# A change to a kernel

A Trainium2 kernel in raw Bass. Each change is traced through the code before it is run; then its result is given, and at the end why.

## The inputs

From the reference program:

~~~python
kernel_name = 'mk_decoder_preln_d1_seqx_r4_d7a339'
~~~

The reference program's inputs, by name, type and shape:

~~~text
x: float32 [8, 256, 512]
ctx_2048: float32 [8, 256, 512]
L0_attn_q_w: float32 [512, 512]
L0_attn_q_b: float32 [512]
L0_attn_k_w: float32 [512, 512]
L0_attn_k_b: float32 [512]
L0_attn_v_w: float32 [512, 512]
L0_attn_v_b: float32 [512]
L0_attn_o_w: float32 [512, 512]
L0_attn_o_b: float32 [512]
L0_xattn_ssm_kernel: float32 [32, 512]
L0_xattn_D: float32 [32]
L0_ffn_gate_weight: float32 [16, 512]
L0_ffn_expert_bias: float32 [16]
L0_ffn_gate_proj: float32 [16, 256, 512]
L0_ffn_up_proj: float32 [16, 256, 512]
L0_ffn_down_proj: float32 [16, 512, 256]
L0_ffn_shared_gate: float32 [256, 512]
L0_ffn_shared_up: float32 [256, 512]
L0_ffn_shared_down: float32 [512, 256]
~~~

## The kernel

This version passes the check below. Parts that the changes do not touch are left out, as marked.

~~~python
from contextlib import ExitStack
import numpy as np
import concourse.bass as bass
from concourse import mybir
F32 = mybir.dt.float32
F32R = mybir.dt.float32r
I32 = mybir.dt.int32
U32 = mybir.dt.uint32
ALU = mybir.AluOpType
ACT = mybir.ActivationFunctionType
AX_X = mybir.AxisListType.X
AX_XY = mybir.AxisListType.XY
P = 128
B, S, D = 8, 256, 512
NT = B * S // P
TPB = S // P
DC = D // P
HEADS, HD = 16, 32
CH, CD = 32, 8
NPAIR = CD * (CD + 1) // 2
GPD = P // HD
NE, I_FF = 16, 256
IC = I_FF // P
TOPK = 4
SLOT_T = 4
SLOT = SLOT_T * P
NSLOT = B * S * TOPK // SLOT + NE - 1
NFULL = B * S * TOPK // SLOT
NROW = NSLOT * SLOT
NCOL = NROW // P
# ... lines 31 to 36 left out
YGAP = 64
def decoder_program(nc, x, ctx2, qwT, kwT, vwT, owT, q_b, k_b, v_b, o_b, ssm, dskip, gateT, ebias,
                    gu_w, dn_w, c_ident, c_block, c_head, c_lt4, c_tri, c_free, c_slotk,
                    c_tok, out):
    with ExitStack() as ctx:
        def sb(name, shape, dt=F32):
            return ctx.enter_context(nc.sbuf_tensor(name, shape, dt))
        def sem(name):
            return ctx.enter_context(nc.semaphore(name))
# ... lines 46 to 51 left out
        PS = ctx.enter_context(nc.psum_tensor("PS", [P, 8, 512], F32))
        X = sb("X", [P, NT, D])
        ident = sb("ident", [P, P])
# ... lines 55 to 58 left out
        qER = sb("qER", [P, 2, DC, S])
# ... lines 60 to 70 left out
        WH = sb1("WH", [P, 4, DC, D], F32R)
        WL = sb1("WL", [P, 4, DC, D], F32R)
# ... lines 73 to 92 left out
        KV = sb1("KV", [P, DC, P + GPD])
# ... lines 94 to 109 left out
        w_hi = sem("w_hi")
        w_lo = sem("w_lo")
# ... lines 112 to 133 left out
        def wait_apart(eng, semaphore, value):
            if eng.engine not in passed:
                passed[eng.engine] = sem(f"passed_{len(passed)}")
            eng.wait_ge(semaphore, value)
            eng.sem_inc(passed[eng.engine], 1)
# ... lines 139 to 143 left out
        def products(pool, i, k):
# ... lines 145 to 149 left out
            nc.gpsimd.tensor_tensor(o[:, :, 0:4 * CD].rearrange("p a (s j) -> p a s j", s=4),
                                    a[:, :, 0:CD].unsqueeze(2).broadcast_to([P, LB, 4, CD]), shifted,
                                    ALU.mult).then_inc(prod_done[k], 1)
            nc.gpsimd.tensor_tensor(o[:, :, 4 * CD:], a[:, :, 0:4], a[:, :, 4:8], ALU.mult).then_inc(prod_done[k], 1)
# ... lines 154 to 157 left out
        def convolve(pe, i, k, chunks=range(DC)):
# ... lines 159 to 161 left out
            for c in chunks:
                for m in range(c + 1):
                    mm = pe.matmul(PS[:, DC * k + c].rearrange("p (b n) -> p b n", n=YGAP)[:, :, 0:NPAIR],
                                   Tz[k][:, (c - m) * P:(c - m + 1) * P], prod[k][:, m], start=(m == 0), stop=(m == c))
                mm.then_inc(conv_ps[k], 1)
        @block_.sync
        def _(sp):
# ... lines 169 to 173 left out
            sp.dma_start(ident[:], c_ident).then_inc(x_in[0], 16)
# ... lines 175 to 205 left out
        def rstd(pool, ln, b):
            wait_apart(pool, mvs[ln], TPB * (b + 1))
            nc.gpsimd.tensor_scalar(ve[ln][:], mv[ln][:, :, 1], LN_EPS, None, ALU.add).then_inc(ves[ln], 1)
# ... lines 209 to 211 left out
        def _(pool):
# ... lines 213 to 217 left out
            pool.wait_ge(w_hi, 2)
            nc.gpsimd.tensor_tensor(WL[:, 1], wstage[:, 1], WH[:, 1].bitcast(F32), ALU.subtract).then_inc(ko_lo, 1)
            rstd(pool, 0, 1)
            pool.wait_ge(w_hi, 4)
            nc.gpsimd.tensor_tensor(WL[:, 3], wstage[:, 3], WH[:, 3].bitcast(F32), ALU.subtract).then_inc(ko_lo, 1)
            pool.wait_ge(ssm_in, 32)
            nc.gpsimd.tensor_tensor(kpad[:, P - 1:P], kpad[:, P - 1:P], dsk[:], ALU.add).then_inc(kpad_done, 1)
# ... lines 225 to 235 left out
        def _(act):
            def split_hi(i):
                act.wait_ge(w_in[i], 16)
                act.activation(WH[:, i], wstage[:, i], ACT.Copy).then_inc(w_hi, 1)
# ... lines 240 to 289 left out
        def _(dve):
# ... lines 291 to 300 left out
            def ln_norm(ln, b):
                dve.wait_ge(rss[ln], b + 1)
                dve.wait_ge(trs[ln], TPB * b)
                for t in range(TPB):
                    dve.tensor_scalar(xn[ln][:, t], X[:, TPB * b + t], mv[ln][:, t, 0:1], rs[ln][:, t:t + 1],
                                      ALU.subtract, ALU.mult).then_inc(xns[ln], 1)
            def x_lo(b):
                for t in range(TPB):
                    dve.wait_ge(xT_hi, TPB * b + t + 1)
                    dve.tensor_tensor(xTl[:, :, t * P:(t + 1) * P], PS[:, 6 + t].rearrange("p (c n) -> p c n", c=DC),
                                      xTh[:, :, t * P:(t + 1) * P].bitcast(F32), ALU.subtract).then_inc(xT_lo, 1)
            def qp(b):
                dve.wait_ge(q_act, (DC + 1) * (b + 1))
                dve.tensor_tensor(qpT[:], qE[:], qR[:], ALU.add).then_inc(qp_done, 1)
            def k_bias(b):
                for t in range(TPB):
                    dve.wait_ge(k_ps, TPB * b + t + 1)
                    dve.tensor_tensor(kt[:, t], PS[:, t], kb[:], ALU.add).then_inc(kt_done, 1)
# ... lines 319 to 321 left out
            def k_phi(b):
                for t in range(TPB):
                    dve.wait_ge(k_act, TPB * b + t + 1)
                    dve.scalar_tensor_tensor(out=kp[:, t], in0=kt[:, t], scalar=0.0, in1=kE[:, t], op0=ALU.max,
                                             op1=ALU.add).then_inc(kp_done, 1)
            def v_bias(b):
                for t in range(TPB):
                    dve.wait_ge(v_ps, TPB * b + t + 1)
                    dve.tensor_tensor(v1[:, t, :, 0:P], PS[:, 2 + t].rearrange("p (c n) -> p c n", c=DC),
                                      vb[:].rearrange("p (c n) -> p c n", c=DC), ALU.add).then_inc(v_done, 1)
            def kv_mask(b):
                dve.wait_ge(kv_ps, b + 1)
                for h in range(2):
                    ps = PS[:, 4 + h, 0:2 * (P + 1)].rearrange("p (c n) -> p c n", c=2)
                    dve.tensor_tensor(KV[:, 2 * h:2 * h + 2, 0:P], ps[:, :, 0:P],
                                      block[:].unsqueeze(1).broadcast_to([P, 2, P]), ALU.mult).then_inc(kv_done, 1)
                    dve.tensor_tensor(KV[:, 2 * h:2 * h + 2, P:], ps[:, :, P:P + 1].broadcast_to([P, 2, GPD]),
                                      headm[:].unsqueeze(1).broadcast_to([P, 2, GPD]), ALU.mult).then_inc(kv_done, 1)
            def att_norm(b):
                dve.wait_ge(att_ps, TPB * (b + 1))
                dve.tensor_scalar(dn[:].rearrange("p (k c h) -> p k c h", k=2 * TPB, c=2),
                                  PS[:, 0:2 * TPB, 0:2 * (P + GPD)].rearrange("p k (c n) -> p k c n", c=2)[:, :, :, P:],
                                  ATT_EPS, None, ALU.add).then_inc(dn_done, 1)
# ... lines 345 to 347 left out
                for k in range(2 * TPB):
                    half = at[:].rearrange("p t (k n) -> p (t k) n", k=2)[:, k]
                    dve.tensor_tensor(half.rearrange("p (c h n) -> p c h n", c=2, n=HD),
# ... lines 351 to 353 left out
                                      .broadcast_to([P, 2, GPD, HD]), ALU.mult).then_inc(at_done, 1)
            def a_lo(b):
                for t in range(TPB):
                    dve.wait_ge(aT_hi, TPB * b + t + 1)
                    dve.tensor_tensor(aTl[:, :, t * P:(t + 1) * P], PS[:, 6 + t].rearrange("p (c n) -> p c n", c=DC),
                                      aTh[:, :, t * P:(t + 1) * P].bitcast(F32), ALU.subtract).then_inc(aT_lo, 1)
            def x_add(b):
                for t in range(TPB):
                    dve.wait_ge(o_ps, TPB * b + t + 1)
                    dve.tensor_tensor(xo[:, t], PS[:, 6 + t], ob[:], ALU.add).then_inc(xo_done, 1)
                for t in range(TPB):
                    dve.wait_ge(xo_done, TPB * b + t + 1)
                    dve.tensor_tensor(X[:, TPB * b + t], X[:, TPB * b + t], xo[:, t], ALU.add).then_inc(x1_done, 1)
# ... lines 367 to 391 left out
            def w_lo_part(i):
                dve.wait_ge(w_hi, i + 1)
                dve.tensor_tensor(WL[:, i], wstage[:, i], WH[:, i].bitcast(F32), ALU.subtract).then_inc(w_lo, 1)
# ... lines 395 to 397 left out
            dve.tensor_scalar(nqb[:], qb[:], -1.0, None, ALU.mult).then_inc(nqb_done, 1)
# ... lines 399 to 410 left out
        def _(pe):
# ... lines 412 to 421 left out
            def qproj(b):
# ... lines 423 to 425 left out
                for c in range(DC):
                    o = PS[:, 4 + c // 2, (c % 2) * S:(c % 2 + 1) * S]
                    for hc in range(DC):
                        w = (0, hc, slice(c * P, (c + 1) * P))
                        mm = three_pass(pe, o, WH[(slice(None),) + w], WL[(slice(None),) + w], xTh[:, hc], xTl[:, hc],
                                        hc == 0, hc == DC - 1)
                    mm.then_inc(q_ps, 1)
            def token_proj(i, srch, srcl, bank, done):
                for t in range(TPB):
                    for c in range(DC):
                        ts = slice(t * P, (t + 1) * P)
                        mm = three_pass(pe, PS[:, bank + t], srch[:, c, ts], srcl[:, c, ts], WH[:, i, c], WL[:, i, c],
                                        c == 0, c == DC - 1)
                    mm.then_inc(done, 1)
# ... lines 440 to 451 left out
            def kv(b):
# ... lines 453 to 455 left out
                for c in range(DC):
                    o = PS[:, 4 + c // 2, (c % 2) * (P + 1):(c % 2 + 1) * (P + 1)]
                    for t in range(TPB):
                        mm = pe.matmul(o, kp[:, t, c * P:(c + 1) * P], v1[:, t, c], start=(t == 0), stop=(t == TPB - 1))
                mm.then_inc(kv_ps, 1)
            def att(b):
                pe.wait_ge(kv_done, 4 * (b + 1))
                pe.wait_ge(qp_done, b + 1)
                for t in range(TPB):
                    for c in range(DC):
                        o = PS[:, 2 * t + c // 2, (c % 2) * (P + GPD):(c % 2 + 1) * (P + GPD)]
                        mm = pe.matmul(o, qpT[:, c, t * P:(t + 1) * P], KV[:, c], start=True, stop=True)
                    mm.then_inc(att_ps, 1)
            def t2(b):
                pe.wait_ge(xns[1], TPB * (b + 1))
                pe.wait_ge(xo_done, TPB * (b + 1))
                pe.wait_ge(xT_lo, TPB * (b + 3) if not isinstance(b, int) else TPB * min(b + 3, B))
                transpose_tiles(xn[1], 6, trs[1])
            def step(b, first=False, last=False):
# ... lines 475 to 482 left out
                pe.wait_ge(w_lo, 2)
# ... lines 484 to 493 left out
            pe.wait_ge(w_hi, 1)
            pe.wait_ge(w_lo, 1)
# ... lines 496 to 543 left out
        with nc.Block() as block_:
# ... lines 545 to 572 left out
            def _(pool):
# ... lines 574 to 583 left out
                nc.gpsimd.tensor_tensor(gw_hl[:, :, 1], gw[:], gw_hl[:, :, 0].bitcast(F32), ALU.subtract).then_inc(fixed_lo, 1)
# ... lines 585 to 611 left out
            def _(dve):
                def shifted_by(ap, offset, dims):
                    return bass.AP(tensor=ap.tensor, offset=ap.offset + offset, ap=[ap.ap[0], ap.ap[1]] + dims)
                def terms_ahead(i, k):
# ... lines 616 to 621 left out
                    dve.tensor_tensor(t[:, :, :, :, 0], y[:, :, 0:4 * CD].rearrange("p a (s j) -> p a s j", s=4),
                                      shifted_by(q, 0, [[1, 4], [1, CD]]), ALU.mult).then_inc(y_read[k], 1)
                    half = y[:, :, 4 * CD:NPAIR]
                    dve.tensor_tensor(t[:, :, 3, :, 1].rearrange("p a (t j) -> p a t j", t=2),
                                      half.unsqueeze(2).broadcast_to([P, LB, 2, 4]),
                                      q[:, :, 4:12].rearrange("p a (t j) -> p a t j", t=2), ALU.mult).then_inc(y_read[k], 1)
                def terms_behind(i, k):
                    y, q = Y[k][:].rearrange("p a s n -> p a (s n)"), Q2[k][:]
                    t = term[k][:].rearrange("p s a j u -> p a s j u")
                    dve.tensor_tensor(t[:, :, 0:3, :, 1], shifted_by(y, WRAP - 1, [[YROW - 1, 3], [1, CD]]),
                                      shifted_by(q, CD - 1, [[-1, 3], [1, CD]]), ALU.mult).then_inc(term_behind, 1)
                def reduce(i, k):
                    dve.wait_ge(y_read[k], 2 * (i + 1))
                    wait_apart(dve, term_behind, 2 * i + k + 1)
                    dve.tensor_reduce(QYh[:, :, bass.ds((2 * i + k) * CD, CD)], term[k][:].rearrange("p s a j u -> p a j s u"),
                                      AX_XY, ALU.add).then_inc(reduced, 1)
# ... lines 638 to 654 left out
        NG = NT // SLOT_T
        NX = 3
# ... lines 657 to 662 left out
        def xT(g, low):
            return in_halves(xT01, QYr, g, low)
        def y_shared(g):
            return in_halves(y01, QY, g, 0)
        xTh5, xTl5 = xT(0, 1), xT(1, 1)
# ... lines 668 to 671 left out
        sg5 = [sb(f"sg5{c}", [P, SLOT]) for c in range(IC)]
        hh5 = [sb(f"hh5{c}", [P, SLOT]) for c in range(IC)]
        hTh5 = sb("hTh5", [P, IC, SLOT], F32R)
        hTl5 = sb("hTl5", [P, IC, SLOT], F32R)
# ... lines 676 to 682 left out
        table_row = sb("table_row", [P, 1])
        eb = sb("eb", [P, NE])
        lt4 = sb("lt4", [P, 4, 4])
        tri = sb("tri", [P, P])
# ... lines 687 to 693 stand in the diff
        MB = sb("MB", [P, NT, NE])
        g_hi, g_lo = sb("g_hi", [P, NT * 4, 2]), sb("g_lo", [P, NT * 4, 2])
        g_a, g_b, g_c, GS = (sb(n, [P, NT * 4]) for n in ("g_a", "g_b", "g_c", "GS"))
        g_gt, g_eq = sb("g_gt", [P, NT, 4, 4]), sb("g_eq", [P, NT, 4, 4])
        V8 = sb("V8", [P, NT, 8])
        I8 = sb("I8", [P, NT, 8], U32)
# ... lines 700 to 715 stand in the diff
        LOW, HIF, TOKV = (sb(n, [P, NT, TOPK]) for n in ("LOW", "HIF", "TOKV"))
        LAST = sb("LAST", [P, 1], I32)
        SLE = xn3[2][:, 0:NSLOT * NE].rearrange("p (s e) -> p s e", e=NE)
        ESF = sb("ESF", [P, NSLOT])
        IDX = sb("IDX", [P, NCOL], U32)
        WPOS = sb("WPOS", [P, NCOL])
        ES = sb("ES", [P, NSLOT], I32)
        MORE = sb("MORE", [P, 1], I32)
        HOT = 2
        lowhot = [Tzr[k][:].rearrange("p (r n) -> p r n", r=TOPK) for k in range(HOT)]
        colhot = [C2r[k][:].rearrange("p a j -> p (a j)")[:, 0:TOPK * NCOL]
                  .rearrange("p (r n) -> p r n", r=TOPK) for k in range(HOT)]
        r_in, es_done = sem("r_in"), sem("es_done")
# ... lines 729 to 733 left out
        lg_done, score_done, chain = sem("lg_done"), sem("score_done"), sem("route_step")
        sel_done, we_done, count_ps = sem("sel_done"), sem("we_done"), sem("count_ps")
        low_hot, col_hot, hot_used, idx_ready = sem("low_hot"), sem("col_hot"), sem("hot_used"), sem("idx_ready")
        w_in5 = [sem("gate_up0_in"), sem("gate_up1_in"), sem("down_in")]
        w_hi5, w_lo5 = sem("expert_hi"), sem("expert_lo")
        idx_done, idy_done, xg_in, add_out = sem("idx_done"), sem("idy_done"), sem("xg_in"), sem("add_out")
        xT_ps5, xT_hi5, xT_lo5 = sem("xT_ps5"), sem("xT_hi5"), sem("xT_lo5")
# ... lines 741 to 746 stand in the diff
        def bank_chunks(bank):
            return PS[:, bank].rearrange("p (c n) -> p c n", c=DC)
        def tile_columns(i):
            return slice((i % SLOT_T) * P, (i % SLOT_T + 1) * P)
        def expert_part(w, part):
            return gu_part(w, part) if part < IC else w[:, DC:].rearrange("p c n -> p (c n)")
# ... lines 753 to 756 left out
        with nc.Block() as block_:
            @block_.sync
            def _(sp):
                sp.dma_start(eb[:], bass.AP(tensor=ebias.tensor, offset=0, ap=[[0, P], [1, NE]])).then_inc(r_in, 16)
                for dst, src in ((lt4, c_lt4), (tri, c_tri), (free, c_free), (slotk, c_slotk), (tok, c_tok)):
                    sp.dma_start(dst[:], src).then_inc(r_in, 16)
# ... lines 763 to 766 left out
                sp.dma_start(xs_d[0:B * S].rearrange("(t p) n -> p t n", p=P)[:, :, D:], WE[:]).then_inc(we_out, 16)
# ... lines 768 to 798 left out
                store_group(NG - 1)
# ... lines 800 to 808 left out
            def _(pool):
                def rstd3(i):
                    k = i % 4
                    wait_apart(pool, mv3s, i + 1)
                    nc.gpsimd.tensor_scalar(ve3[k][:], mv3[k][:, 1:2], LN_EPS, None, ALU.add).then_inc(ve3s, 1)
                    pool.wait_ge(ve3s, i + 1)
                    nc.gpsimd.tensor_tensor(rs3[k][:], ve3[k][:], nhalf[:, 0:1], ALU.pow).then_inc(rs3s, 1)
# ... lines 816 to 822 stand in the diff
                    nc.gpsimd.tensor_tensor(hTl5[:, c], hh5[c][:], hTh5[:, c].bitcast(F32), ALU.subtract).then_inc(h_lo5, 1)
                def gathers(s, first=False):
                    if not first:
                        wait_apart(pool, xT_ps5, DC * s)
# ... lines 827 to 833 left out
                def weights(s):
                    wait_apart(pool, xg_in, 16 * SLOT_T * (s + 1))
                    e = expert_of(pool, s)
                    nc.gpsimd.tensor_copy(WPOS[:, bass.ds(SLOT_T * s, SLOT_T)].unsqueeze(2), xg[:, :, bass.ds(e + D, 1)]
                                          ).then_inc(wpos_done, 1)
                def scatters(s, first=False):
# ... lines 840 to 843 left out
                    for t in range(SLOT_T):
                        wait_apart(pool, yo_done, SLOT_T * (s + NG) + t + 1)
                        nc.gpsimd.indirect_dma_start(out=out, out_offset=bass.IndirectOffsetOnAxis(ap=idy[:, t:t + 1], axis=0),
                                                     in_=yo[:, t], in_offset=None, compute_op=ALU.add).then_inc(add_out, 16)
                def body(s):
# ... lines 849 to 871 stand in the diff
                weights(1)
                gathers(2)
                wait_apart(pool, x3_out, 16 * NT)
                scatters(0, first=True)
                with pool.Fori(2, NFULL - 1) as s:
                    body(s)
                with pool.Fori(NFULL - 1, NSLOT - 1) as s:
                    with pool.If(s < last):
                        body(s)
# ... lines 881 to 885 left out
            def _(act):
                def norm(i):
                    k = i % 4
                    if i >= NX:
                        act.wait_ge(xs_out[i % NX], 16 * (i // NX))
                        act.wait_ge(t4_ps, i - NX + 1)
                    wait_apart(act, nb3s, i + 1)
                    act.activation(xn3[i % NX], X[:, i], ACT.Identity, scale=rs3[k][:], bias=nb3[k][:]).then_inc(xn3_done, 1)
                def x3_hi(i):
# ... lines 895 to 908 stand in the diff
                    act.activation(y_shared(g)[:, t], PS[:, 6 + t % 2], ACT.Copy).then_inc(yo_done, 1)
                def w_hi(s, part):
                    wait_apart(act, w_in5[part], 16 * (s + 1))
                    act.activation(expert_part(wh, part), expert_part(ws, part), ACT.Copy).then_inc(w_hi5, 1)
# ... lines 913 to 915 left out
                def y_out(s, t, first=False):
# ... lines 917 to 919 left out
                    act.wait_ge(y_ps5, SLOT_T * (s + NG) + t + 1)
                    act.activation(yo[:, t], PS[:, 6 + t % 2], ACT.Copy, scale=WPOS[:, bass.ds(SLOT_T * s + t, 1)]
                                   ).then_inc(yo_done, 1)
                def next_parts(s, final=False):
                    hid_hi(s + NG, 0)
                    w_hi(s, 2)
                    if not final:
                        w_hi(s + 1, 0)
                        for d in range(DC):
                            x_hi(s + 1, d)
                def body(s, final=False):
                    second = isinstance(s, int) and s == 1
                    silu(s - 1 + NG, 1)
                    hid_hi(s - 1 + NG, 1)
                    w_hi(s, 1)
                    silu(s + NG, 0)
                    for t in range(SLOT_T):
                        y_out(s - 1, t, second)
# ... lines 938 to 971 stand in the diff
                    body(s)
                with act.Fori(NFULL - 1, NSLOT - 1) as s:
                    with act.If(s < last):
                        body(s)
                body(last, final=True)
                silu(last + NG, 1)
                hid_hi(last + NG, 1)
# ... lines 979 to 981 left out
            def _(pe):
                def t3(i):
                    if i >= 2:
                        pe.wait_ge(x2_done, i - 1)
                    for c in range(DC):
                        mm = pe.transpose(PS[:, 4 + i % 2, c * P:(c + 1) * P], QY[:, c, i // TPB, (i % TPB) * P:(i % TPB + 1) * P],
                                          ident[:])
                    mm.then_inc(t3_ps, 1)
                def t4(i):
                    pe.wait_ge(xn3_done, i + 1)
                    if i >= 2:
                        pe.wait_ge(xT_lo, i - 1)
                    for c in range(DC):
                        mm = pe.transpose(PS[:, 6 + i % 2, c * P:(c + 1) * P], xn3[i % NX][:, c * P:(c + 1) * P], ident[:])
                    mm.then_inc(t4_ps, 1)
                def router(i):
                    pe.wait_ge(xT_lo, i + 1)
                    o = PS[:, 3, 2 * NE * i:2 * NE * (i + 1)]
                    for c in range(DC):
                        both = gw_hl[:, c].rearrange("p a e -> p (a e)")
                        pe.matmul(o, xT(i // SLOT_T, 0)[:, c, tile_columns(i)], both, start=(c == 0), stop=False)
                        mm = pe.matmul(o, xT(i // SLOT_T, 1)[:, c, tile_columns(i)], both, start=False, stop=(c == DC - 1))
                    mm.then_inc(rt_ps, 1)
                def gate_up5(n, c, d, xh, xl):
                    for m in range(2):
                        col = slice(m * P, (m + 1) * P)
                        mm = three_pass(pe, PS[:, 2 * c + m], gu_block(wh, c, d)[:, col], gu_block(wl, c, d)[:, col],
                                        xh[:, d], xl[:, d], d == 0, d == DC - 1)
                    if d == DC - 1:
                        mm.then_inc(gu_ps5, 1)
                def down5(n, t, first=False):
                    if t == 0:
                        pe.wait_ge(h_lo5, IC * (n + 1))
                    if not (first and t < 2):
                        pe.wait_ge(yo_done, SLOT_T * n + t - 1)
                    tok_ = slice(t * P, (t + 1) * P)
                    for c in range(IC):
                        mm = three_pass(pe, PS[:, 6 + t % 2], hTh5[:, c, tok_], hTl5[:, c, tok_], wh[:, DC + c], wl[:, DC + c],
                                        c == 0, c == IC - 1)
                    mm.then_inc(y_ps5, 1)
                def place(t):
                    p = t % HOT
                    pe.wait_ge(low_hot, t + 1)
                    pe.wait_ge(col_hot, TOPK * (t + 1))
                    for r in range(TOPK):
# ... lines 1027 to 1039 stand in the diff
                    for t in range(SLOT_T):
                        down5(g, t, first=(g == 0))
                        if placing is not None:
                            place(placing + t)
                def x_transposed(s, d):
                    if d == 0:
                        pe.wait_ge(xg_in, 16 * SLOT_T * (s + 1))
                    if not (isinstance(s, int) and s == 0 and d < 2):
                        pe.wait_ge(xT_lo5, DC * s + d - 1)
                    for t in range(SLOT_T):
                        mm = pe.transpose(PS[:, 4 + d % 2, t * P:(t + 1) * P], xg[:, t, d * P:(d + 1) * P], ident[:])
                    mm.then_inc(xT_ps5, 1)
                def slot_gate_up(s, c, d):
                    if d == 0:
                        pe.wait_ge(w_lo5, NPART * s + c + 1)
                        pe.wait_ge(hh_done5, IC * (s + NG) + c - 1)
                    if c == 0:
                        pe.wait_ge(xT_lo5, DC * s + d + 1)
                    gate_up5(s + NG, c, d, xTh5, xTl5)
                def body(s, final=False):
                    for d in range(DC):
# ... lines 1061 to 1068 stand in the diff
                            x_transposed(s + 1, d)
# ... lines 1070 to 1098 stand in the diff
                pe.wait_ge(es_done, 2)
                last = last_slot(pe)
                body(0)
                body(1)
                with pe.Fori(2, NFULL - 1) as s:
                    body(s)
                with pe.Fori(NFULL - 1, NSLOT - 1) as s:
                    with pe.If(s < last):
                        body(s)
                body(last, final=True)
                pe.wait_ge(w_lo5, NPART * (last + 1))
                for t in range(SLOT_T):
                    down5(last + NG, t)
            @block_.vector
            def _(dve):
                def x2(i):
                    dve.wait_ge(t3_ps, i + 1)
                    dve.tensor_tensor(X[:, i], X[:, i], PS[:, 4 + i % 2], ALU.add).then_inc(x2_done, 1)
# ... lines 1117 to 1122 left out
                def x3_lo(i):
                    dve.wait_ge(xT_hi, i + 1)
                    dve.tensor_tensor(xT(i // SLOT_T, 1)[:, :, tile_columns(i)], bank_chunks(6 + i % 2),
                                      xT(i // SLOT_T, 0)[:, :, tile_columns(i)].bitcast(F32), ALU.subtract).then_inc(xT_lo, 1)
# ... lines 1127 to 1133 left out
                def link(ins):
                    steps[0] += 1
                    ins.then_inc(chain, 1)
                    dve.wait_ge(chain, steps[0])
                def post(ins):
                    steps[0] += 1
                    ins.then_inc(chain, 1)
                def tt(o, a, b, op):
                    link(dve.tensor_tensor(o, a, b, op))
                def tt_post(o, a, b, op):
                    post(dve.tensor_tensor(o, a, b, op))
                def reduce(o, a):
                    link(dve.tensor_reduce(o, a, AX_X, ALU.add))
                dve.wait_ge(rt_ps, NT)
                dve.tensor_reduce(LG[:], PS[:, 3].rearrange("p (t a e) -> p t e a", t=NT, a=2), AX_X, ALU.add).then_inc(lg_done, 1)
                dve.wait_ge(r_in, 16 * 6)
# ... lines 1150 to 1164 left out
                tt(g_eq[:].rearrange("p t g h -> p t (g h)"), g_eq[:].rearrange("p t g h -> p t (g h)"),
                   lt4[:].rearrange("p g h -> p (g h)").unsqueeze(1).broadcast_to([P, NT, 16]), ALU.mult)
                tt(g_gt[:], g_gt[:], g_eq[:], ALU.add)
                reduce(g_a[:], g_gt[:].rearrange("p t g h -> p (t g) h"))
                link(dve.tensor_scalar(g_b[:], g_a[:], 1.5, None, ALU.is_lt))
                link(dve.tensor_scalar(g_c[:], g_b[:], BIG, -BIG, ALU.mult, ALU.add))
                mquad = MB[:].rearrange("p t (g k) -> p (t g) k", k=4)
                tt(mquad, quad, g_b[:].unsqueeze(2).broadcast_to([P, NT * 4, 4]), ALU.mult)
                tt(mquad, mquad, g_c[:].unsqueeze(2).broadcast_to([P, NT * 4, 4]), ALU.add)
# ... lines 1174 to 1179 left out
                    dve.max_index(I8[:, t], V8[:, t], MB[:, t]).then_inc(chain, 1)
                dve.wait_ge(chain, steps[0])
                link(dve.tensor_copy(EF[:], I8[:, :, 0:TOPK]))
                tt(OH.rearrange("p t r e -> p (t r) e"), EF[:].rearrange("p t r -> p (t r)").unsqueeze(2).broadcast_to([P, NT * TOPK, NE]),
# ... lines 1184 to 1220 stand in the diff
                post(dve.tensor_scalar(HII[:], DI[:], 7, None, ALU.arith_shift_right))
                link(dve.tensor_scalar(LOWI[:], DI[:], SLOT - 1, None, ALU.bitwise_and))
                post(dve.tensor_copy(HIF[:], HII[:]))
                link(dve.tensor_copy(LOW[:], LOWI[:]))
                tt_post(TOKV[:], tok[:, 0:NT].unsqueeze(2).broadcast_to([P, NT, TOPK]), LOW[:], ALU.subtract)
                link(dve.tensor_scalar(LOWI[:], DI[:], P - 1, None, ALU.bitwise_and))
                link(dve.tensor_copy(LOW[:], LOWI[:]))
                def one_hots(t):
# ... lines 1229 to 1239 stand in the diff
                   free[:, 0:NSLOT].unsqueeze(2).broadcast_to([P, NSLOT, NE]), ALU.is_le)
                reduce(ESF[:], SLE)
                dve.tensor_scalar(ES[:], ESF[:], float(NE - 1), None, ALU.min).then_inc(es_done, 1)
                link(dve.tensor_scalar(LAST[:], ends[:, NE - 1:NE], -1.0, None, ALU.add))
                dve.tensor_scalar(MORE[:], LAST[:], -float(NFULL - 1), None, ALU.add).then_inc(es_done, 1)
# ... lines 1245 to 1247 left out
                dve.tensor_tensor(IDX[:].rearrange("p (s t) -> p s t", t=SLOT_T), PS[:, 5, 0:NCOL].rearrange("p (s t) -> p s t", t=SLOT_T),
                                  tok[:, NT:].unsqueeze(1).broadcast_to([P, NSLOT, SLOT_T]), ALU.add).then_inc(idx_ready, 1)
                def w_lo(s, part):
                    dve.wait_ge(w_hi5, NPART * s + part + 1)
                    dve.tensor_tensor(expert_part(wl, part), expert_part(ws, part), expert_part(wh, part).bitcast(F32),
                                      ALU.subtract).then_inc(w_lo5, 1)
                def x_lo(s, d):
                    dve.wait_ge(xT_hi5, DC * s + d + 1)
                    dve.tensor_tensor(xTl5[:, d], PS[:, 4 + d % 2], xTh5[:, d].bitcast(F32), ALU.subtract).then_inc(xT_lo5, 1)
                def hidden(s, c):
                    wait_apart(dve, h_lo5, IC * (s + NG) + c - 1)
                    dve.wait_ge(silu5, IC * (s + NG) + c + 1)
                    dve.tensor_tensor(hh5[c][:], PS[:, 2 * c + 1], sg5[c][:], ALU.mult).then_inc(hh_done5, 1)
                def hid_lo(s, c):
                    dve.wait_ge(h_hi5, IC * (s + NG) + c + 1)
                    dve.tensor_tensor(hTl5[:, c], hh5[c][:], hTh5[:, c].bitcast(F32), ALU.subtract).then_inc(h_lo5, 1)
                def add_shared(g):
# ... lines 1265 to 1275 stand in the diff
                    w_lo(s, 2)
                    if not final:
                        w_lo(s + 1, 0)
                        for d in range(DC):
                            x_lo(s + 1, d)
# ... lines 1281 to 1299 stand in the diff
                    with dve.If(s < last):
                        body(s)
                body(last, final=True)
                hidden(last, 1)
                hid_lo(last, 1)
# ... lines 1305 to 1307 left out
def lay_out(x, ctx_2048, L0_attn_q_w, L0_attn_q_b, L0_attn_k_w, L0_attn_k_b, L0_attn_v_w, L0_attn_v_b,
# ... lines 1309 to 1317 left out
    gu = np.stack([g, u], axis=1).reshape(NE + 1, 2, IC, P, DC, P).transpose(0, 5, 2, 4, 1, 3)
# ... lines 1319 to 1327 left out
        np.eye(P, dtype=np.float32),
# ... lines 1329 to 1351 left out
~~~

## The check

Each version is built for the chip and then run in the instruction-level simulator with its race detector on. The run must end, and the outputs must be finite and agree with the reference within bounds. A version can fail by a data race, a semaphore race, a deadlock, NaN or inf, wrong values, a read of memory that it has not written, or a refusal by the build. The simulator fills memory that was never written with NaN and refuses most reads of bytes that still belong to an earlier tile.

## Change 1, to the kernel above

~~~diff
--- before.py
+++ after.py
@@ -687,7 +687,8 @@
         free = sb("free", [P, P])
         slotk = sb("slotk", [P, B * S // SLOT])
         tok = sb("tok", [P, NT + SLOT_T])
-        ones = sb("ones", [P, P])
+        tri_r, ones_r = sb("tri_r", [P, P], F32R), sb("ones_r", [P, P], F32R)
+        lower = sb("lower", [P, NE, NE])
         LG = sb("LG", [P, NT, NE])
         SC = sb("SC", [P, NT, NE])
         BI = sb("BI", [P, NT, NE])
@@ -700,16 +701,15 @@
         EF = sb("EF", [P, NT, TOPK])
         OH = qER[:, 1].rearrange("p c s -> p (c s)").rearrange("p (t r e) -> p t r e", t=NT, r=TOPK)
         OT = xn3_all[:, 0:2].rearrange("p k n -> p (k n)").rearrange("p (t r e) -> p t r e", t=NT, r=TOPK)
-        SEL = sb("SEL", [P, NT, NE])
+        SELr = sb("SEL", [P, NT + 1, NE], F32R)
+        SEL = SELr[:, 0:NT].bitcast(F32)
         SM = sb("SM", [P, NT, NE])
         WE = sb("WE", [P, NT, NE])
         dsum, drec = sb("dsum", [P, NT]), sb("drec", [P, NT])
-        TOT = sb("TOT", [P, NT, NE])
-        acc = [qER[:, 0, 2 * k].rearrange("p (t e) -> p t e", t=NT) for k in range(2)]
         NSK = sb("NSK", [P, NE, B * S // SLOT])
         NS = sb("NS", [P, NE])
-        se = [sb(f"se{k}", [P, NE]) for k in range(2)]
-        base = sb("base", [P, NE])
+        before = qER[:, 0, 0].rearrange("p (e f) -> p e f", e=NE)
+        base, ends = sb("base", [P, NE]), sb("ends", [P, NE])
         POS = sb("POS", [P, NT, NE])
         DEST = sb("DEST", [P, NT, TOPK])
         DI, LOWI, HII = (sb(n, [P, NT, TOPK], I32) for n in ("DI", "LOWI", "HII"))
@@ -741,6 +741,11 @@
         gu_ps5, silu5, up5, hh_done5 = sem("gu_ps5"), sem("silu5"), sem("up5"), sem("hh_done5")
         h_hi5, h_lo5, y_ps5, yo_done, wpos_done = sem("h_hi5"), sem("h_lo5"), sem("y_ps5"), sem("yo_done"), sem("wpos_done")
         NPART = IC + 1
+        halves = [(0, 0), (1, 0), (0, 1), (1, 1)] + [(g, c) for g in range(2, NG) for c in range(IC)]
+        free_ready = sem("free_ready")
+        free_ps = PS[:, 5, P:2 * P]
+        def turn(n, c):
+            return halves.index((n, c)) if isinstance(n, int) and n < NG else IC * n + c
         def all_rows_out(eng):
             for k in range(NX):
                 wait_apart(eng, xs_out[k], 16 * len(range(k, NT, NX)))
@@ -816,7 +821,7 @@
                     wait_apart(pool, rs3s, i + 1)
                     nc.gpsimd.tensor_scalar(nb3[k][:], mv3[k][:, 0:1], rs3[k][:], -1.0, ALU.mult, ALU.mult).then_inc(nb3s, 1)
                 def hidden(g, c):
-                    wait_apart(pool, up5, IC * g + c + 1)
+                    wait_apart(pool, up5, turn(g, c) + 1)
                     nc.gpsimd.tensor_tensor(hh5[c][:], hh5[c][:], sg5[c][:], ALU.mult).then_inc(hh_done5, 1)
                 def hid_lo(g, c):
                     wait_apart(pool, h_hi5, IC * g + c + 1)
@@ -849,23 +854,31 @@
                     weights(s)
                     gathers(s + 1)
                     scatters(s - 1)
-                nc.gpsimd.memset(ones[:], 1.0).then_inc(memsets, 1)
+                nc.gpsimd.memset(ones_r[:].bitcast(I32), 0x3F800000).then_inc(memsets, 1)
+                nc.gpsimd.memset(SELr[:, NT].bitcast(I32), 0).then_inc(memsets, 1)
+                wait_apart(pool, r_in, 16 * 6)
+                nc.gpsimd.tensor_copy(tri_r[:], tri[:]).then_inc(memsets, 1)
                 for i in range(NT):
                     rstd3(i)
-                for g in range(NG - 1):
-                    for c in range(IC):
-                        hidden(g, c)
-                        hid_lo(g, c)
-                hidden(NG - 1, 0)
+                hidden(0, 0)
+                hid_lo(0, 0)
+                hidden(1, 0)
+                hidden(0, 1)
+                hid_lo(0, 1)
+                hid_lo(1, 0)
+                hidden(1, 1)
+                hid_lo(1, 1)
+                for c in range(IC):
+                    hidden(2, c)
+                    hid_lo(2, c)
+                hidden(3, 0)
+                hid_lo(3, 0)
                 wait_apart(pool, idx_ready, 1)
                 all_rows_out(pool)
                 wait_apart(pool, we_out, 16)
                 wait_apart(pool, zero_out, 32 * SLOT_T)
                 wait_apart(pool, es_done, 2)
                 gathers(0, first=True)
-                hid_lo(NG - 1, 0)
-                hidden(NG - 1, 1)
-                hid_lo(NG - 1, 1)
                 last = last_slot(pool)
                 weights(0)
                 gathers(1)
@@ -895,14 +908,14 @@
                     act.wait_ge(t4_ps, i + 1)
                     act.activation(xT(i // SLOT_T, 0)[:, :, tile_columns(i)], bank_chunks(6 + i % 2), ACT.Copy).then_inc(xT_hi, 1)
                 def silu(n, c):
-                    act.wait_ge(gu_ps5, IC * n + c + 1)
+                    act.wait_ge(gu_ps5, turn(n, c) + 1)
                     act.activation(sg5[c][:], PS[:, 2 * c], ACT.Silu).then_inc(silu5, 1)
                 def up(g, c):
                     if g > 0:
                         wait_apart(act, h_lo5, IC * (g - 1) + c + 1)
                     act.activation(hh5[c][:], PS[:, 2 * c + 1], ACT.Copy).then_inc(up5, 1)
                 def hid_hi(n, c):
-                    act.wait_ge(hh_done5, IC * n + c + 1)
+                    act.wait_ge(hh_done5, turn(n, c) + 1)
                     act.activation(hTh5[:, c], hh5[c][:], ACT.Copy).then_inc(h_hi5, 1)
                 def y_shared_out(g, t):
                     act.wait_ge(y_ps5, SLOT_T * g + t + 1)
@@ -938,34 +951,49 @@
                     next_parts(s, final)
                 act.activation(table_row[:], ident[:, 0:1], ACT.Sigmoid)
                 for i in range(NT):
-                    norm(i)
                     if i > 0:
                         x3_hi(i - 1)
+                    norm(i)
+                    if i == 2 * SLOT_T + 1:
+                        silu(0, 0)
+                        up(0, 0)
+                act.activation(table_row[:], ident[:, 0:1], ACT.Sigmoid)
                 x3_hi(NT - 1)
                 act.wait_ge(lg_done, 1)
                 act.activation(SC[:], LG[:], ACT.Sigmoid).then_inc(score_done, 1)
-                for g in range(NG):
-                    silu(g, 0)
-                    up(g, 0)
-                    if g > 0:
-                        for t in range(SLOT_T):
-                            y_shared_out(g - 1, t)
-                    if g == NG - 1:
-                        w_hi(0, 0)
-                    hid_hi(g, 0)
-                    silu(g, 1)
-                    up(g, 1)
-                    if g < NG - 1:
-                        hid_hi(g, 1)
+                def shared_out(g):
+                    for t in range(SLOT_T):
+                        y_shared_out(g, t)
+                hid_hi(0, 0)
+                silu(1, 0)
+                up(1, 0)
+                silu(0, 1)
+                up(0, 1)
+                hid_hi(0, 1)
+                shared_out(0)
+                hid_hi(1, 0)
+                silu(1, 1)
+                up(1, 1)
+                hid_hi(1, 1)
+                shared_out(1)
+                for c in range(IC):
+                    silu(2, c)
+                    up(2, c)
+                    hid_hi(2, c)
+                silu(3, 0)
+                up(3, 0)
+                shared_out(2)
+                w_hi(0, 0)
+                hid_hi(3, 0)
+                silu(3, 1)
+                hid_hi(3, 1)
+                w_hi(0, 1)
+                shared_out(3)
                 for d in range(DC):
                     x_hi(0, d)
-                hid_hi(NG - 1, 1)
                 act.wait_ge(es_done, 2)
                 last = last_slot(act)
-                w_hi(0, 1)
                 silu(NG, 0)
-                for t in range(SLOT_T):
-                    y_shared_out(NG - 1, t)
                 next_parts(0)
                 body(1)
                 with act.Fori(2, NFULL - 1) as s:
@@ -1027,13 +1055,13 @@
                         mm = pe.matmul(PS[:, 5, 0:NCOL], lowhot[p][:, r], colhot[p][:, r],
                                        start=(t == 0 and r == 0), stop=(t == NT - 1 and r == TOPK - 1))
                     mm.then_inc(hot_used, 1)
+                def shared_step(g, c, d):
+                    if g > 0 and d == 0:
+                        pe.wait_ge(up5, turn(g - 1, c) + 1)
+                    gate_up5(g, c, d, xT(g, 0), xT(g, 1))
                 def shared_gate_up(g, c, placing=None):
-                    if g == 0 and c == 1:
-                        pe.wait_ge(lg_done, 1)
-                    if g > 0:
-                        pe.wait_ge(hh_done5, IC * g + c - 1)
                     for d in range(DC):
-                        gate_up5(g, c, d, xT(g, 0), xT(g, 1))
+                        shared_step(g, c, d)
                         if placing is not None:
                             place(placing + d)
                 def shared_down(g, placing=None):
@@ -1061,8 +1089,8 @@
                         slot_gate_up(s, 0, d)
                     if not (isinstance(s, int) and s == 0):
                         pe.wait_ge(w_lo5, NPART * s)
-                    for t in range(SLOT_T):
-                        down5(s - 1 + NG, t)
+                        for t in range(SLOT_T):
+                            down5(s - 1 + NG, t)
                     for d in range(DC):
                         slot_gate_up(s, 1, d)
                         if not final:
@@ -1070,29 +1098,39 @@
                 t3(0)
                 t3(1)
                 for i in range(NT):
-                    t4(i)
                     if i + 2 < NT:
                         t3(i + 2)
+                    if 0 <= i - SLOT_T - 1 < DC:
+                        shared_step(0, 0, i - SLOT_T - 1)
+                    if 0 <= i - 2 * SLOT_T - 2 < DC:
+                        shared_step(1, 0, i - 2 * SLOT_T - 2)
+                    t4(i)
                     if i > 0:
                         router(i - 1)
                 router(NT - 1)
-                shared_gate_up(0, 0)
+                pe.wait_ge(r_in, 16 * 6)
+                pe.matmul(free_ps, ident[:], free[:], start=True, stop=True).then_inc(free_ready, 1)
+                pe.wait_ge(lg_done, 1)
                 shared_gate_up(0, 1)
-                shared_gate_up(1, 0)
+                shared_down(0)
+                shared_step(1, 1, 0)
+                shared_step(1, 1, 1)
                 pe.wait_ge(sel_done, 1)
-                pe.wait_ge(r_in, 16 * 6)
-                pe.wait_ge(memsets, 5)
-                sel = SEL[:].rearrange("p t e -> p (t e)")
-                pe.matmul(PS[:, 4, 0:NT * NE], tri[:], sel, start=True, stop=True)
-                pe.matmul(PS[:, 4, NT * NE:], ones[:], sel, start=True, stop=True).then_inc(count_ps, 1)
-                shared_down(0)
-                shared_gate_up(1, 1)
+                pe.wait_ge(memsets, 7)
+                pe.matmul(PS[:, 4, 0:(NT + 1) * NE], tri_r[:], SELr[:].rearrange("p t e -> p (t e)"), start=True, stop=False)
+                for t in range(NT):
+                    mm = pe.matmul(PS[:, 4, (t + 1) * NE:(NT + 1) * NE].rearrange("p (t e) -> p t e", e=NE), ones_r[:],
+                                   SELr[:, t].unsqueeze(1).broadcast_to([P, NT - t, NE]), start=False, stop=(t == NT - 1))
+                mm.then_inc(count_ps, 1)
+                shared_step(1, 1, 2)
+                shared_step(1, 1, 3)
+                shared_down(1)
                 shared_gate_up(2, 0, placing=0)
-                shared_down(1, placing=SLOT_T)
-                shared_gate_up(2, 1, placing=2 * SLOT_T)
-                shared_gate_up(3, 0, placing=3 * SLOT_T)
-                shared_down(2)
+                shared_gate_up(2, 1, placing=SLOT_T)
+                shared_gate_up(3, 0, placing=2 * SLOT_T)
+                shared_down(2, placing=3 * SLOT_T)
                 shared_gate_up(3, 1)
+                shared_down(3)
                 pe.wait_ge(idx_ready, 1)
                 for d in range(DC):
                     x_transposed(0, d)
@@ -1184,37 +1222,25 @@
                    free[:, 0:NE].unsqueeze(1).broadcast_to([P, NT * TOPK, NE]), ALU.is_equal)
                 all_rows_out(dve)
                 tt(OT[:, :, 0:2], OH[:, :, 0:2], OH[:, :, 2:4], ALU.add)
-                dve.tensor_tensor(SEL[:], OT[:, :, 0], OT[:, :, 1], ALU.add).then_inc(sel_done, 1)
+                dve.tensor_tensor(SELr[:, 0:NT], OT[:, :, 0], OT[:, :, 1], ALU.add).then_inc(sel_done, 1)
                 dve.wait_ge(sel_done, 1)
-                tt(SM[:], SC[:], SEL[:], ALU.mult)
+                tt(SM[:], SC[:], SEL, ALU.mult)
                 reduce(dsum[:], SM[:])
                 link(dve.tensor_scalar(dsum[:], dsum[:], 1e-20, None, ALU.add))
                 link(dve.reciprocal(drec[:], dsum[:]))
                 dve.scalar_tensor_tensor(out=WE[:], in0=SM[:], scalar=2.5, in1=drec[:].unsqueeze(2).broadcast_to([P, NT, NE]),
                                          op0=ALU.mult, op1=ALU.mult).then_inc(we_done, 1)
+                link(dve.tensor_scalar(lower[:], free[:, 0:NE].unsqueeze(1).broadcast_to([P, NE, NE]), 0.0, None, ALU.add))
+                tt(lower[:], free[:, 0:NE].unsqueeze(2).broadcast_to([P, NE, NE]), lower[:], ALU.is_gt)
                 dve.wait_ge(count_ps, 1)
-                link(dve.tensor_copy(TOT[:].rearrange("p t e -> p (t e)"), PS[:, 4, NT * NE:]))
-                cur, k, n = TOT, 1, 0
-                while k < NT:
-                    nxt = acc[n % 2]
-                    post(dve.tensor_copy(nxt[:, 0:k], cur[:, 0:k]))
-                    tt(nxt[:, k:], cur[:, k:], cur[:, 0:NT - k], ALU.add)
-                    cur, k, n = nxt, 2 * k, n + 1
-                tt(NSK[:], cur[:, NT - 1].unsqueeze(2).broadcast_to([P, NE, B * S // SLOT]),
+                tt(NSK[:], PS[:, 4, NT * NE:(NT + 1) * NE].unsqueeze(2).broadcast_to([P, NE, B * S // SLOT]),
                    slotk[:].unsqueeze(1).broadcast_to([P, NE, B * S // SLOT]), ALU.is_gt)
                 reduce(NS[:], NSK[:])
-                tt_post(POS[:], cur[:], TOT[:], ALU.subtract)
-                cur, k, n = NS, 1, 0
-                while k < NE:
-                    nxt = se[n % 2]
-                    post(dve.tensor_copy(nxt[:, 0:k], cur[:, 0:k]))
-                    tt(nxt[:, k:], cur[:, k:], cur[:, 0:NE - k], ALU.add)
-                    cur, k, n = nxt, 2 * k, n + 1
-                ends = cur
-                tt(base[:], ends[:], NS[:], ALU.subtract)
-                link(dve.tensor_scalar(base[:], base[:], float(SLOT), None, ALU.mult))
-                tt(POS[:], POS[:], base[:].unsqueeze(1).broadcast_to([P, NT, NE]), ALU.add)
-                tt(POS[:].rearrange("p t e -> p (t e)"), POS[:].rearrange("p t e -> p (t e)"), PS[:, 4, 0:NT * NE], ALU.add)
+                tt(before, lower[:], NS[:].unsqueeze(1).broadcast_to([P, NE, NE]), ALU.mult)
+                reduce(base[:], before)
+                post(dve.tensor_tensor(ends[:], base[:], NS[:], ALU.add))
+                link(dve.scalar_tensor_tensor(out=POS[:], in0=base[:].unsqueeze(1).broadcast_to([P, NT, NE]), scalar=float(SLOT),
+                                              in1=PS[:, 4, 0:NT * NE].rearrange("p (t e) -> p t e", t=NT), op0=ALU.mult, op1=ALU.add))
                 tt(OT, OH, POS[:].unsqueeze(2).broadcast_to([P, NT, TOPK, NE]), ALU.mult)
                 reduce(DEST[:], OT)
                 link(dve.tensor_copy(DI[:], DEST[:]))
@@ -1229,11 +1255,12 @@
                     p = t % HOT
                     if t >= HOT:
                         wait_apart(dve, hot_used, t - HOT + 1)
-                    dve.tensor_tensor(lowhot[p], free[:].unsqueeze(1).broadcast_to([P, TOPK, P]),
+                    dve.tensor_tensor(lowhot[p], free_ps.unsqueeze(1).broadcast_to([P, TOPK, P]),
                                       LOW[:, t].unsqueeze(2).broadcast_to([P, TOPK, P]), ALU.is_equal).then_inc(low_hot, 1)
                     for r in range(TOPK):
-                        dve.tensor_scalar(colhot[p][:, r], free[:, 0:NCOL], HIF[:, t, r:r + 1], TOKV[:, t, r:r + 1],
+                        dve.tensor_scalar(colhot[p][:, r], free_ps[:, 0:NCOL], HIF[:, t, r:r + 1], TOKV[:, t, r:r + 1],
                                           ALU.is_equal, ALU.mult).then_inc(col_hot, 1)
+                dve.wait_ge(free_ready, 1)
                 one_hots(0)
                 one_hots(1)
                 tt(SLE, ends[:].unsqueeze(1).broadcast_to([P, NSLOT, NE]),
@@ -1265,11 +1292,9 @@
                     for t in range(SLOT_T):
                         wait_apart(dve, yo_done, SLOT_T * g + t + 1)
                         dve.tensor_tensor(X[:, SLOT_T * g + t], X[:, SLOT_T * g + t], y_shared(g)[:, t], ALU.add).then_inc(x3_done, 1)
-                def body(s, final=False, added=None):
+                def body(s, final=False):
                     hidden(s - 1, 1)
                     hid_lo(s - 1, 1)
-                    if added is not None:
-                        add_shared(added)
                     w_lo(s, 1)
                     hidden(s, 0)
                     hid_lo(s, 0)
@@ -1281,19 +1306,22 @@
                 add_shared(0)
                 add_shared(1)
                 w_lo(0, 0)
+                hidden(-1, 1)
+                hid_lo(-1, 1)
+                w_lo(0, 1)
                 add_shared(2)
                 for d in range(DC):
                     x_lo(0, d)
                 dve.wait_ge(es_done, 2)
                 last = last_slot(dve)
-                w_lo(0, 1)
+                add_shared(3)
                 hidden(0, 0)
                 hid_lo(0, 0)
                 w_lo(0, 2)
                 w_lo(1, 0)
                 for d in range(DC):
                     x_lo(1, d)
-                body(1, added=NG - 1)
+                body(1)
                 with dve.Fori(2, NFULL - 1) as s:
                     body(s)
                 with dve.Fori(NFULL - 1, NSLOT - 1) as s:
~~~

### Trace

1. Hunks in order.
   - Allocations: `ones` becomes `tri_r`, `ones_r` (F32R) and `lower`. `SELr` gains a 17th column block. `TOT`, `acc` and `se` go; `before` aliases `qER[:, 0, 0]`.
   - Names: `halves`, `turn`, `free_ready`, and `free_ps = PS[:, 5, P:2 * P]`.
   - Pool: `hidden` waits by `turn`; three `memsets` increments replace one; new half order, and (3,1) is dropped.
   - ACT: `silu`, `hid_hi` and the main sequence are reordered.
   - PE: `shared_step` runs inside the t3/t4 loop; free copy into bank 5; counts by accumulation in bank 4; placements shifted.
   - DVE: prefix sums replaced, one-hots read `free_ps`, and `hidden(-1, 1)`/`hid_lo(-1, 1)` are added.

2. Turn numbers. `halves` gives (0,0)=0, (1,0)=1, (0,1)=2, (1,1)=3, (2,0)=4, (2,1)=5, (3,0)=6, (3,1)=7. PE finishes gate-ups in that order, and ACT `silu`/`up` and Pool `hidden` use the same order. `hid_hi` and `hid_lo` run (0,0), (0,1), (1,0), (1,1), and so on, matching `IC * g + c + 1`. The counts agree.

3. Does overwriting early halves hurt? `silu(1, 0)` rewrites `sg5[0]` after `hid_hi(0, 0)`, which waited for `hh_done5` 1, so Pool has read it. `up(1, 0)` waits for `h_lo5` 1. `hid_hi(1, 0)` rewrites `hTh5[:, 0]` after `shared_out(0)` has seen `y_ps5` reach 4. Each overwrite follows its last reader.

4. Can the early gate-ups read missing xT or block? `shared_step(0, 0, 0)` runs at i=5, after `router(3)` waited `xT_lo` 4. `shared_step(1, 0, 0)` runs at i=10, after `router(7)`, and waits `up5` 1. ACT gives that after `norm(9)`, whose predecessor `x3_hi(8)` needs only t4(8). PE reaches t4(8) without it. `silu(0, 0)` needs d=3 of half (0,0), issued at i=8. No cycle appears in the printed lines; DVE's loop order at 1127-1133 is left out.

5. Removed waits. The bank 3 router result was protected by `lg_done` at (0,1); `pe.wait_ge(lg_done, 1)` still stands before `shared_gate_up(0, 1)`. For g>0 the bank wait became `up5` of the previous group's half with the same c, and `silu` precedes `up` on ACT, so both banks have been read or are covered by in-order ACT.

6. Two engines now raise `h_lo5`: Pool's `hid_lo(3, 0)` and DVE's `hid_lo(-1, 1)`. DVE may increment first, making 7 without Pool. Who waits for 7? DVE `hidden(0, 0)` does, with 2*4+0-1=7. Before it stands `add_shared(3)`, needing `yo_done` 16, hence `down5(3, 0)`, which waits `h_lo5` 8. Both increments have already landed by then. `hidden(-1, 1)` itself waits 6, before DVE's own increment; its `silu5` 8 follows `hid_hi(3, 0)` and so `hh_done5` 7. The suspicion is closed by `add_shared(3)`.

7. Deadlock around the hand-over. DVE `hidden(-1, 1)` feeds ACT `hid_hi(3, 1)`, then DVE `hid_lo(-1, 1)`, ACT `w_hi(0, 1)`, DVE `w_lo(0, 1)`. PE `shared_down(3)` gets `h_lo5` 8 and ACT then does `shared_out(3)`. `w_hi(0, 0)` rewrites weights after `silu(3, 0)`, meaning all c=0 products are done; `w_hi(0, 1)` comes after (3,1). It closes.

8. Count matmuls. The tri product starts bank 4 over 17*16=272 columns. For t=0 the ones product adds to columns 16..271, for t=7 to 128..271, for t=15 to 256..271. Block t holds its own triangle plus earlier totals, and block 16 holds the grand total because `SELr[:, NT]` is zero. By the Trainium skill's PSUM page, a matmul without the first flag adds where the bits are set, and the tri product sets them all. Bank 4's previous reader x2(14) is covered by `router(15)`. `memsets` goes from a needed 5 to 7, matching one removed and three added. `lower` is e>f, so `base` and `ends` are right; 256 elements fit `before`.

9. The free copy. `pe.matmul(free_ps, ident[:], free[:], start=True, stop=True)` writes bank 5, columns 128..255, after `r_in` 96 and after x2(15) has read bank 5. DVE waits `free_ready` 1 before `one_hots(0)`. The bytes are therefore valid. The placement `start` at t=0 clears bits, not data, so `free_ps` survives.

10. Who else is in bank 5 while DVE reads `free_ps`? `place(t)` writes `PS[:, 5, 0:NCOL]`, the same bank over all four quadrants. Trip t=0: `one_hots(0)` raises `low_hot` to 1 and `col_hot` to 4. PE's `place(0)` waits exactly those and then writes bank 5. DVE goes straight to `one_hots(1)`; `if t >= HOT` is false, so no wait intervenes, and `lowhot[1]` is computed from `free_ps` in bank 5. Nothing orders that read against `place(0)`.

11. Middle trip t=8: `one_hots(8)` waits `hot_used` 7, so place(0..6) are done. `place(7)` needs only `low_hot` 8 and `col_hot` 32, both met by `one_hots(7)`. PE may write bank 5 for tile 7 while DVE reads bank 5 for tile 8. At t=15, `one_hots(15)` waits `hot_used` 14, leaving `place(14)` open. The double buffer `HOT = 2` is what permits the overlap. The loop for t≥2 is in left-out lines, but trips 0 and 1 are printed and already show it.

12. Do disjoint columns save it? The Trainium skill's PSUM page states that a TensorE write and a VectorE read in one bank and quadrant collide even at disjoint columns, and that semaphores must guard by bank. Earlier the one-hots read `free` in SBUF, so this pairing is new. Are the engines held apart by another line? Between `free_ready` and `idx_ready`, only `low_hot`, `col_hot` and `hot_used` join the two, and they leave one place unordered against the next one-hot.

13. Remaining places: DVE reads one PSUM tensor with SBUF partners in the NSK, POS and `lowhot` instructions, which is legal. The integer memsets through bitcast into F32R are plausible; the builder's rule for rounded operands is not shown.

14. Weighing: waits, counts and values hold, and no deadlock appears. The fault met is the bank 5 pairing of `place(t)` writes with `one_hots(t + 1)` reads, present from the first tile. It should be reported as a PSUM bank conflict; the residual doubt is whether overlap is judged by bank or by byte range.

Verdict before the run: it fails with a data race (chance of passing: 27 in 100).

### Result

The version failed with a data race.

~~~text
PsumBankConflict: PSUM bank conflict (core 0): PE WRITE(PS) and the earlier DVE READ(PS) both use PSUM bank 5, partitions 0-31, and nothing orders them: the earlier instruction is DVE instruction #594 and engine PE is only synchronized with DVE instructions through #589.
Prior Instruction I-5369 : DVE TensorScalarPtr out=[dt.float32r@C21_rounded_set+372:[[512, 128], [1, 124]]] in=[dt.float32@PS_set+2688:[[4096, 128], [1, 124]], dt.float32@HIF_set+7:[[64, 128], [1, 1]], dt.float32@TOKV_set+7:[[64, 128], [1, 1]]] op0=AluOpType.is_equal reverse0=False op1=AluOpType.mult reverse1=False apply_transpose=False is_tensor_scalar_addr=False is_scalar_tensor_tensor=False is_tensor_tensor_scan=False negate_second_output=False  update:S[col_hot]++1
Current Instruction I-4098 :  PE Matmult wait:S[col_hot]>=4 out=[dt.float32@PS_set+2560:[[4096, 128], [1, 124]]] in=[dt.float32r@C20_rounded_set:[[512, 128], [1, 124]], dt.float32r@Tz0_rounded_set:[[512, 128], [1, 128]]] start_tensor_calc=True stop_tensor_calc=False tile_size=(128, 128) tile_position=(0, 0) 
~~~

## Trying a fix

Steps 10 to 12 found this fault. PE's write at `PS_set+2560` is `place(0)` with `col_hot` 4; DVE's read at +2688 is `free_ps` in `one_hots(1)`, #594, while PE knows DVE through #589. A repair must keep `free_ps` outside the placement bank. Bank 4 qualifies: counts fill columns 0 to 271 and finish before `count_ps`.

~~~diff
--- before.py
+++ after.py
@@ -744,5 +744,5 @@
         halves = [(0, 0), (1, 0), (0, 1), (1, 1)] + [(g, c) for g in range(2, NG) for c in range(IC)]
         free_ready = sem("free_ready")
-        free_ps = PS[:, 5, P:2 * P]
+        free_ps = PS[:, 4, 3 * P:4 * P]
         def turn(n, c):
             return halves.index((n, c)) if isinstance(n, int) and n < NG else IC * n + c
~~~

Columns 384 to 511 clear the 272 count columns. PE writes them after `router(15)`, and DVE reads them after `count_ps`; bank 4 is next written by `x_transposed(0, 0)`, after `idx_ready`. The tri product's `start=True` clears bits and leaves the copied data, as `kv` already relies on. No count or space changes. The remaining risk is a later fault in the reordered hand-over that this early stop hid. Chance of passing: 82 in 100.

The patched version passed the check.

The pass bears out that `free_ps` in bank 4 leaves the one-hots and `place` in different banks, and the check found no second fault; the patched version was not run on a chip. The sentence before the patch that a repair must keep `free_ps` outside the placement bank is too strong: waits that order each `place` against the one-hot reads would also remove the fault, at the price of their overlap. The patch cures the fault: it adds no wait, and keeps the overlap of `place(t)` with `one_hots(t + 1)` and the PSUM copy. That the earlier readers of bank 4 are done at the free copy rests partly on left-out DVE lines. No printed line needs the same mending.

## Why change 1 failed

The rule that decides the case is per bank and quadrant: the Trainium skill's PSUM page says that a TensorE write and a VectorE read there collide when they run at the same time, even at disjoint columns.

In the kernel before the change `place` wrote the same bank, but the one-hots read `free` in SBUF, so between the one-hots and `place` the semaphores of the double buffer had only `lowhot` and `colhot` to guard.

A run on the chip could go wrong if the accesses overlap: that page gives `PSUM_COLLISION` and wrong read data. Not run.

The trace in hindsight. The forecast was right, and steps 10 and 11 decided it; their counts hold.

Step 12 is false in "only `low_hot`, `col_hot` and `hot_used` join the two": after the `free_ready` increment PE also has `pe.wait_ge(lg_done, 1)`, `pe.wait_ge(sel_done, 1)` and the `count_ps` increment. All precede the one-hots, so none orders the pair.

The ordering after x2(14) and x2(15) in steps 8 and 9 rested partly on left-out DVE lines, and step 13's "plausible" was a guess. The first result settles step 14's doubt of bank against byte range, and the build accepted the memsets. The patched version's pass shows that the checker met no second fault.

To carry over. When a change moves an operand of VectorE from SBUF into PSUM, list every TensorE write and every ScalarE access to the same bank and quadrant that nothing orders against the reads. A double buffer's semaphores can release the writer for one tile while the next tile's read is still running, and disjoint columns do not separate them.
